# A change to a kernel

A Trainium2 kernel in raw Bass. Each change is traced through the code before it is run; then its result is given, and at the end why.

## The inputs

From the reference program:

~~~python
kernel_name = 'mk_hybrid_d1_jaxref_r4_37da21'
~~~

The reference program's inputs, by name, type and shape:

~~~text
L0_attn_a_x: float32 [2, 2048, 256]
L0_attn_a_Wqkv: float32 [256, 192]
L0_attn_a_Wout: float32 [64, 256]
L0_attn_a_bout: float32 [256]
L0_attn_b_Wq: float32 [256, 256]
L0_attn_b_bq: float32 [256]
L0_attn_b_Wk: float32 [256, 256]
L0_attn_b_bk: float32 [256]
L0_attn_b_Wv: float32 [256, 256]
L0_attn_b_bv: float32 [256]
L0_attn_b_Wo: float32 [256, 256]
L0_attn_b_bo: float32 [256]
L0_ffn_ln_gamma: float32 [256]
L0_ffn_ln_beta: float32 [256]
L0_ffn_abel_w: float32 [256, 256]
L0_ffn_abel_b: float32 [256]
L0_ffn_moe_gate_w: float32 [256, 8]
L0_ffn_moe_gate_b: float32 [8]
L0_ffn_ew1: float32 [8, 256, 512]
L0_ffn_eb1: float32 [8, 512]
L0_ffn_ew2: float32 [8, 512, 256]
L0_ffn_eb2: float32 [8, 256]
L0_ffn_gens: float32 [3, 256, 256]
L0_ffn_gc_w: float32 [512, 1]
L0_ffn_gc_b: float32 [1]
~~~

## The kernel

This version passes the check below. Parts that the changes do not touch are left out, as marked.

~~~python
from collections import namedtuple
from contextlib import ExitStack
import concourse.bass as bass
from concourse import mybir
F32, F32R, BF16, I32 = mybir.dt.float32, mybir.dt.float32r, mybir.dt.bfloat16, mybir.dt.int32
ACT, ALU, AX = mybir.ActivationFunctionType, mybir.AluOpType, mybir.AxisListType
P = 128
EPS = 1e-5
BANK = 512
LOWEST = -3.0e38
Early = namedtuple("Early", "first_rows rows_of choose locate turn raise_ residual route logits rank turn_rows")
Stage = namedtuple("Stage", "sync gpsimd vector scalar tensor norm statistics early")
def build(nc, d, out):
    B, N, C = d["L0_attn_a_x"].shape
    HD = d["L0_attn_a_Wout"].shape[0]
    E, _, H = d["L0_ffn_ew1"].shape
# ... lines 17 to 20 left out
    NT = T // P
    BT = N // P
    KC = C // P
    HC = H // P
    GT = BANK // P
    NG = NT // GT
# ... lines 27 to 35 left out
    with ctx:
# ... lines 37 to 59 left out
        ew2 = sb("ew2", [P, HC, E, C])
# ... lines 61 to 78 left out
        onesb = sb("onesb", [P, P], BF16)
# ... lines 80 to 93 left out
        bank = ctx.enter_context(nc.psum_tensor("bank", [P, 8, BANK], F32))
# ... lines 95 to 103 left out
        class Arena:
            def __init__(self, flat):
                self.flat, self.at = flat, 0
            def take(self, *shape, dt=F32, rows=P):
# ... lines 108 to 113 left out
                assert self.at <= self.flat.shape[1], self.at
# ... lines 115 to 129 left out
        HH = HC // 2
        FOLDS = E
        def half(n):
            return n // 2, slice(n % 2 * HH, (n % 2 + 1) * HH)
        def turn_half(pe, n, b):
            e, hs = half(n)
            for c in range(KC):
                for h in range(HH):
                    last = pe.transpose(bank[:, b, (c * HH + h) * P:(c * HH + h + 1) * P],
                                        ew2[:, hs.start + h, e, c * P:(c + 1) * P], ident[:])
            return last
        def fold_half(pe, b, turned, rotation):
            for h in range(HH):
                for c in range(KC):
                    last = pe.matmul(bank[:, b, h * C:(h + 1) * C], turned[:, c, h * P:(h + 1) * P], rotation[:, c, :],
                                     start=(c == 0), stop=(c == KC - 1))
            return last
        def f32r(view):
            return view.bitcast(F32R)
        def psum(b, n=1):
            return bank[:, b:b + n, :].rearrange("p a b -> p (a b)")
        def copy(eng, o, i, scale=1.0):
            return eng.activation(o, i, ACT.Copy, scale=scale)
        def raised(eng, o, i):
            return eng.activation(o, i, ACT.Copy, bias=1.0)
        def weights():
# ... lines 156 to 208 left out
            with nc.Block() as block:
                @block.sync
                def _(sp):
# ... lines 212 to 222 left out
                    assert len(small) == 11
# ... lines 224 to 243 left out
                    for c in range(HC):
                        sp.dma_start(ew2[:, c, :, :], d["L0_ffn_ew2"][:, c * P:(c + 1) * P, :].rearrange("e p h -> p e h")
# ... lines 246 to 250 left out
                def _(pool):
                    n = 0
                    def then(ins):
                        nonlocal n
                        n += 1
                        ins.then_inc(order, 1)
                        pool.wait_ge(order, n)
# ... lines 258 to 287 left out
                    pool.memset(onesb[:], 1.0).then_inc(consts, 1)
# ... lines 289 to 294 left out
                    def then(ins):
                        nonlocal n
                        n += 1
                        ins.then_inc(dve, 1)
                        v.wait_ge(dve, n)
# ... lines 300 to 390 left out
                def _(act):
                    act.dma_start(gens, d["L0_ffn_gens"].rearrange("m (c p) j -> p m c j", p=P)).then_inc(w_gens, 16)
                    for m in range(NROT):
                        act.wait_ge(AT_ps, m + 1)
                        copy(act, AT[:, m], bank[:, m, :].rearrange("p (c j) -> p c j", c=KC)).then_inc(AT_ok, 1)
                    for m in range(NROT):
                        act.wait_ge(A3_ps, m + 1)
                        copy(act, A3[:, m], bank[:, m, :].rearrange("p (c j) -> p c j", c=KC)).then_inc(A3_ok, 1)
                    for m in range(NROT):
                        act.wait_ge(A3T_ps, m + 1)
                        copy(act, AT[:, m], bank[:, NROT + m, :].rearrange("p (c j) -> p c j", c=KC)).then_inc(A3T_ok, 1)
                    act.wait_ge(s_ok, 1)
                    s = act.value_load(sqi[0:1, 0:1], min_val=1, max_val=24)
                    with act.Fori(0, s) as i:
                        for m in range(NROT):
                            act.wait_ge(sq_T, i * NROT + (m + 1))
                            copy(act, AT[:, m], bank[:, m, :].rearrange("p (c j) -> p c j", c=KC)).then_inc(ET_ok, 1)
                    for q in range(2):
                        act.wait_ge(rot_T, q + 1)
                        copy(act, AT[:, 0], bank[:, 0, :].rearrange("p (c j) -> p c j", c=KC)).then_inc(rot_TS, 1)
                    act.wait_ge(at_ps, 1)
                    copy(act, wa[:], bank[:, 0, :].rearrange("p (c j) -> p c j", c=KC), C ** -0.5).then_inc(at_ok, 1)
                    act.wait_ge(at_ps, 2)
                    copy(act, woT, bank[:, 1, :].rearrange("p (c j) -> p c j", c=KC)).then_inc(at_ok, 1)
                    act.wait_ge(at_ps, 3)
                    copy(act, wvo[:], bank[:, 2, :].rearrange("p (c j) -> p c j", c=KC)).then_inc(at_ok, 1)
                    act.wait_ge(eb2_T, 1)
                    copy(act, eb2T, bank[:, 0, 0:KC * E].rearrange("p (c e) -> p c e", c=KC)).then_inc(eb2_TS, 1)
                @block.tensor
                def _(pe):
# ... lines 421 to 485 left out
                    pe.matmul(bank[:, 7, 0:C + E], onesb[0:2 * QROW + 1, :], abbp[:], start=False, stop=True).then_inc(abw_ps, 1)
# ... lines 487 to 508 left out
        def after(eng, semaphore, value):
            if not isinstance(value, int) or value >= 1:
                eng.wait_ge(semaphore, value)
# ... lines 512 to 561 left out
        def context():
# ... lines 563 to 577 left out
            ew2T = [fa.take(KC, HH * P) for _ in range(2)]
            fold_T, fold_TS, fold_Y, fold_ok = sem("fold_T"), sem("fold_TS"), sem("fold_Y"), sem("fold_ok")
            high1 = [fa.take(KC, H) for _ in range(2)]
            rest1 = [fa.take(KC, H) for _ in range(2)]
            rest2 = [fa.take(HH, C) for _ in range(4)]
# ... lines 583 to 587 left out
            assert FOLDS == NG
            with nc.Block() as block:
                @block.sync
                def _(sp):
                    sp.dma_start(turning, R.rearrange("p c j -> p (c j)")).then_inc(st_high, 16)
                    for e in range(E):
# ... lines 594 to 596 left out
                        sp.dma_start(low2[e // 2][:, e % 2 * HH * C:(e % 2 + 1) * HH * C], rest2[e % 4].rearrange("p h c -> p (h c)")
                                     ).then_inc(st2[e % 4], 16)
                        if e % 2:
                            sp.dma_start(high2[e // 2].rearrange("p (h c) -> p h c", h=HC), ew2[:, :, e // 2, :]).then_inc(st_high, 16)
# ... lines 601 to 612 left out
                def _(v):
# ... lines 614 to 618 left out
                    def rest_second(n):
                        e, hs = half(n)
                        v.wait_ge(fold_ok, n + 1)
                        after(v, st2[n % 4], 16 * (n // 4))
                        v.tensor_tensor(rest2[n % 4], bank[:, FY[n % 2], :].rearrange("p (h c) -> p h c", h=HH), ew2[:, hs, e, :],
# ... lines 624 to 664 left out
                def _(act):
                    def turn(n):
                        act.wait_ge(fold_T, n + 1)
                        after(act, fold_Y, n - 1)
                        copy(act, ew2T[n % 2].rearrange("p c h -> p (c h)"), bank[:, 2, :]).then_inc(fold_TS, 1)
                    def high_first(e, o, signal):
                        for c in range(KC):
                            copy(act, f32r(o[:, c]), ew1[:, c, e, :]).then_inc(signal, 1)
                    def folded(n):
                        e, hs = half(n)
                        act.wait_ge(fold_Y, n + 1)
                        copy(act, f32r(ew2[:, hs, e, :]), bank[:, FY[n % 2], :].rearrange("p (h c) -> p h c", h=HH)).then_inc(fold_ok, 1)
                    for g in range(NG + 1):
                        if g < NG:
# ... lines 679 to 681 left out
                            copy(act, lnT[u].rearrange("p c n -> p (c n)"), psum(0, 2)).then_inc(lnT_ok, 1)
# ... lines 683 to 685 left out
                        if g >= 1:
# ... lines 687 to 689 left out
                            copy(act, qT[0:HD, h * BANK:(h + 1) * BANK], bank[0:HD, 5, :]).then_inc(vq_ok, 1)
                            act.wait_ge(ksh_ok, h + 1)
                            copy(act, vs[u], bank[:, 4, :].rearrange("p (t x) -> p t x", t=GT)[:, :, HD:2 * HD]).then_inc(vq_ok, 1)
# ... lines 693 to 698 left out
                    for b in range(B):
                        act.wait_ge(m_ps, b + 1)
                        copy(act, ctxm[0:HD, b, :], bank[0:HD, b, 0:C], HD ** -0.5).then_inc(m_ok, 1)
                @block.tensor
                def _(pe):
# ... lines 704 to 706 left out
                    def fold(n):
                        pe.wait_ge(fold_TS, n + 1)
                        after(pe, rest2_ok, n - 1)
                        fold_half(pe, FY[n % 2], ew2T[n % 2], R).then_inc(fold_Y, 1)
# ... lines 711 to 749 left out
        def mixture(r):
# ... lines 751 to 764 left out
            run = [a.take(E, dt=BF16) for _ in range(2)]
# ... lines 766 to 768 left out
            ones, total = rt.take(NT), rt.take(E)
            done = rt.take(E, dt=I32)
            z, gate, shut = ([rt.take(GT) for _ in range(2)] for _ in range(3))
            zz, gw2 = ([rt.take(GT, 2) for _ in range(2)] for _ in range(2))
            BYP = GT - 1
            dg = Arena(work[:, T - 2 * 3 * BYP * P:T])
            assert rt.at <= T - 2 * 3 * BYP * P
            dg = [dg.take(3 * BYP, P) for _ in range(2)]
            ntile, tincl, ends = rt.take(E), rt.take(E), rt.take(E)
            cmpn, cmpt, weight = rt.take(E, NT), rt.take(SLOTS, E - 1), rt.take(SLOTS, E - 1)
            tf, row, used = rt.take(SLOTS), rt.take(SLOTS), rt.take(SLOTS)
            late = Arena(work[:, T - 2304:T])
            assert rt.at <= T - 2304 or r == 1
            late_R, late_T = late.take(KC, C), late.take(KC, HH * P)
            late_rest = [late.take(HH, C) for _ in range(2)]
            RING = 4
            x = Arena(flat(xh))
            x.take(2 * 2 * (KC + HC) * P)
            xr = [x.take(CW) for _ in range(RING)]
            xrT = [rows[:, u, :, 0:KC * P] for u in range(2)]
            hid = [x.take(H) for _ in range(2)]
            hidT = [rows[:, u, :, KC * P:] for u in range(2)]
            yr = [x.take(CW) for _ in range(RING)]
            junk = x.take(C)
            back = [x.take(1, dt=I32) for _ in range(RING)]
# ... lines 794 to 801 stand in the diff
            if r == 0:
                att_ps, x1_ok = s("att_ps"), s("x1")
                fold_T, fold_TS, fold_Y, fold_ok, rest_ok = s("fold_T"), s("fold_TS"), s("fold_Y"), s("fold"), s("fold_rest")
                turning_ld, late_high = s("rotation_loaded"), s("late_high_stored")
                late_st = [s(f"late_low{k}_stored") for k in range(2)]
            nb_ok, xh_ok, res_ok = s("nb"), s("xh"), s("res")
            xT_ps, xT_ok, ab_ps, gelu_ok, lg_ok = s("xT_ps"), s("xT"), s("dense_ps"), s("gelu"), s("logits")
            cnt_ok, rank_ps, pos_ok, slot_ok, rows_ok = (s("cnt"), s("rank_ps"), s("pos"), s("slot"), s("rows"))
            run_ok, d_ok, ed_ok = s("run"), s("d"), s("ed")
            zab_ok = s("zab")
            lg_ps = s("logits_ps")
            tables_ok, padded, scat = s("tables"), s("padded"), s("scattered")
            TAILS, TEXP, TROW, DONE = range(1, 5)
            x_ld = [s(f"x_loaded{k}") for k in range(RING)]
            y_st = [s(f"y_scattered{k}") for k in range(RING)]
            past = r * SLOTS
            spot_ok, back_ok, zy_ok, y_ok = loop_sems["spot"], loop_sems["back"], loop_sems["zy"], loop_sems["y"]
            xrT_ps, xhigh_ok, xrT_ok, up_ps, hid_ok = (loop_sems["xrT_ps"], loop_sems["xhigh"], loop_sems["xrT"], loop_sems["up_ps"],
                                                       loop_sems["hid"])
            hidT_ps, hhigh_ok, hidT_ok, dn_ps = loop_sems["hidT_ps"], loop_sems["hhigh"], loop_sems["hidT"], loop_sems["down_ps"]
            low_ld = s("weights_loaded")
            bias_ps, bias_ok = s("bias_ps"), s("bias")
            WEIGHTS = 48 if r == 1 else 32
            spilled = [s(f"spilled{k}") for k in range(4)]
            BACK = 32 * NG // 4
            RETURNED = ((xs, xs_out), (ab, ab_out)) if r == 1 else ((xs, xs_out),)
            if r == 1:
                y_ld = [(spilled[k], BACK + 32 * NG // 4) for k in range(RING)]
                z_ok, ez_ok, gate_ok, x2_ok, o_st = s("z"), s("ez"), s("gate"), s("x2"), s("stored")
                xe_ps, xe_ok = s("first_xT_ps"), s("first_xT")
                dg_ok, mix_ps, last_ok = s("diagonals"), s("mix_ps"), s("last_tile")
            FIRST = 2 * RING - 1
            ROUNDS = 2
            PASS = ROUNDS * RING
            TURNS = (SLOTS - 1 - FIRST) // PASS
            HALF = GT // 2
# ... lines 838 to 844 stand in the diff
            step_of = {g: p for p, g in enumerate(ORDER)}
            assert all(step_of[g] < step_of[g + 4] for g in range(NG - 4))
            if r == 0:
                place = [xh[:, tiles(g), :] for g in range(NG)]
            else:
                place = [xh[:, tiles(q), :] if q is not None else work[:, T:T + GT * CW].rearrange("p (t c) -> p t c", t=GT)
                         for q in (6, 7, None, 0, 1, 2, 3, 5)]
            def since(eng, semaphore, value):
                if not isinstance(value, int) or value >= 1:
                    eng.wait_ge(semaphore, past + value)
            def over_tiles(eng, step=None, run=None):
                run = run or (lambda tiles: [step(*t) for t in tiles])
                run([(j, j % RING, j // RING) for j in range(FIRST)])
                with eng.Fori(0, TURNS) as i:
                    run([(i * PASS + k, k % RING, i * ROUNDS + k // RING) for k in range(FIRST, FIRST + PASS)])
                run([(j, j % RING, j // RING) for j in range(TAIL, SLOTS)])
            def is_last(j):
                return isinstance(j, int) and j == SLOTS - 1
            def statistics(v, g):
                if r == 0:
                    v.wait_ge(att_ps, g + 1)
                    for h in range(2):
                        x2 = xs[:, g * GT + 2 * h:g * GT + 2 * h + 2, :].rearrange("p t c -> p (t c)")
# ... lines 868 to 882 left out
            def then(v, ins):
                order.count_one(ins)
                order.settle(v)
# ... lines 886 to 892 left out
            def choose(v, g):
# ... lines 894 to 907 left out
                v.tensor_tensor(run[(g + 1) % 2], run[g % 2], csum, ALU.add).then_inc(run_ok, 1)
                v.wait_ge(run_ok, g + 1)
            def locate(v, g):
                v.wait_ge(rank_ps, g + 1)
                pos = lg[g % 2]
                v.tensor_tensor(pos, ranks,
                                ebase[:].unsqueeze(1).to_broadcast([P, GT, E]), ALU.add).then_inc(pos_ok, 1)
                v.wait_ge(pos_ok, g + 1)
                then(v, v.tensor_tensor(mine, oh[:, :, tiles(g), :], pos.unsqueeze(1).to_broadcast([P, 2, GT, E]), ALU.mult))
                then(v, v.tensor_reduce(posf, mine, AX.X, ALU.add))
                v.tensor_copy(slot[:, :, tiles(g)], posf).then_inc(slot_ok, 1)
            def rows_of(v, g):
                normalise(v, g)
            def choose_first(v, g):
                if g == 0:
                    then(v, v.memset(run[0], 0.0))
                choose(v, g)
            def first_rows(v):
                normalise(v, EARLY_GROUPS)
            def vector(v):
                def dense_gate(g):
                    v.wait_ge(gelu_ok, step_of[g] + 1)
                    for t in range(g * GT, (g + 1) * GT):
                        after(v, zab_ok, GT * step_of[g] + t - g * GT)
                        v.scalar_tensor_tensor(prod, ab[:, t, :], 1.0, gcw[:, 1, :], ALU.mult, ALU.mult,
                                               accum_out=zab[:, t:t + 1]).then_inc(zab_ok, 1)
                def rest_late(n):
                    e, hs = half(FOLDS + n)
                    v.wait_ge(fold_ok, n + 1)
                    after(v, late_st[n % 2], 16 * (n // 2))
                    v.tensor_tensor(late_rest[n % 2], bank[:, fold_bank(n), :].rearrange("p (h c) -> p h c", h=HH), ew2[:, hs, e, :],
                                    ALU.subtract).then_inc(rest_ok, 1)
                LATE = {NG - 4: (0,), NG - 3: (1,), NG - 2: (2, 3)} if r == 0 else {NG - 3: (0,), NG - 2: (1,), NG - 1: (2, 3)}
                assert NG == 8
                if r == 0:
                    then(v, v.memset(run[0], 0.0))
                    statistics(v, 0)
                    statistics(v, 1)
                    normalise(v, 0)
                    statistics(v, 2)
                    normalise(v, 1)
                    statistics(v, 3)
                else:
                    normalise(v, EARLY_GROUPS + 1)
                for g in range(EARLY_GROUPS, NG):
                    choose(v, g)
                    if g == EARLY_GROUPS:
                        locate(v, g)
                    if g + 2 < NG:
                        normalise(v, g + 2)
                    if r == 0 and g + 4 < NG:
# ... lines 959 to 972 stand in the diff
                then(v, v.tensor_tensor(cmpn, cols(total, NT), steps[:].unsqueeze(1).to_broadcast([P, E, NT]), ALU.is_gt))
                then(v, v.tensor_reduce(ntile, cmpn, AX.X, ALU.add))
                then(v, v.tensor_tensor_scan(tincl, ones[:, 0:E], ntile, 0.0, ALU.mult, ALU.add))
                sx = cols(sidx[:], E - 1)
                then(v, v.tensor_tensor(cmpt, sx, tincl[:, 0:E - 1].unsqueeze(1).to_broadcast([P, SLOTS, E - 1]), ALU.is_ge))
                then(v, v.tensor_reduce(texpf, cmpt, AX.X, ALU.add))
                v.tensor_copy(texp, texpf).then_inc(tables_ok, 1)
                then(v, v.tensor_tensor(weight, cmpt, ntile[:, 0:E - 1].unsqueeze(1).to_broadcast([P, SLOTS, E - 1]), ALU.mult))
                then(v, v.tensor_reduce(row, weight, AX.X, ALU.add))
                then(v, v.tensor_tensor(row, sidx[:], row, ALU.subtract))
                then(v, v.tensor_scalar(tf, texpf, float(REGION), float(-E * REGION), ALU.mult, ALU.add))
                then(v, v.scalar_tensor_tensor(row, row, float(P), tf, ALU.mult, ALU.add))
                then(v, v.tensor_scalar(used, sidx[:], tincl[:, E - 1:E], None, ALU.is_lt))
                then(v, v.tensor_tensor(row, row, used, ALU.mult))
                then(v, v.tensor_scalar(row, row, float(E * REGION), None, ALU.add))
                v.tensor_copy(trow, row).then_inc(tables_ok, 1)
                v.tensor_scalar(done, tincl, 1.0, float(past), ALU.max, ALU.add).then_inc(tables_ok, 1)
                v.wait_ge(ed_ok, 1)
                then(v, v.tensor_scalar(wts[:, :, 0], dtop, 1.0, None, ALU.add))
                then(v, v.reciprocal(wts[:, :, 0], wts[:, :, 0]))
# ... lines 993 to 1002 stand in the diff
                    since(v, up_ps, j - 1)
                    q = xrT[k % 2]
                    v.scalar_tensor_tensor(f32r(q[:, 1]), bank[:, k % 2, 0:C], 1.0, q[:, 0], ALU.add, ALU.subtract).then_inc(xrT_ok, 1)
                def route_back(j, k, turn):
                    b = k % RING
                    after(v, y_st[b], 16 * turn)
                    e = texpf[:, j:j + 1] if isinstance(j, int) else texpf[:, bass.ds(j, 1)]
                    v.scalar_tensor_tensor(spot[b], xr[b][:, C + 1:], -2.0 * P * b, xr[b][:, C:C + 1], ALU.max, ALU.add
                                           ).then_inc(spot_ok, 1)
                    v.wait_ge(spot_ok, past + j + 1)
                    v.scalar_tensor_tensor(back[b], xr[b][:, C + 1:], e, spot[b], ALU.not_equal, ALU.add
                                           ).then_inc(back_ok, 1)
                def results_part(j, k, turn):
                    e = v.value_load(texp[0:1, j:j + 1] if isinstance(j, int) else texp[0:1, bass.ds(j, 1)],
                                     min_val=0, max_val=E - 1)
                    v.wait_ge(dn_ps, past + j + 1)
                    after(v, y_st[k], 16 * turn)
                    v.tensor_tensor(yr[k][:, 0:C], bank[:, 6 + k % 2, 0:C], bias[:, bass.ds(e, 1), :], ALU.add).then_inc(y_ok, 1)
                def gate_part(j, k):
                    v.wait_ge(y_ok, past + j + 1)
                    since(v, zy_ok, j)
                    y = yr[k % RING]
                    v.scalar_tensor_tensor(junk, y[:, 0:C], 1.0, gcw[:, 0, :], ALU.mult, ALU.mult,
# ... lines 1026 to 1096 left out
                    for t in range(h * GT, (h + 1) * GT):
                        for k in range(2):
                            pool.indirect_dma_start(out=xg, out_offset=bass.IndirectOffsetOnAxis(ap=slot[:, k, t:t + 1], axis=0),
                                                    in_=place[h][:, t - h * GT, :], in_offset=None).then_inc(scat, 16)
                    if r == 1 and h + 4 < NG:
                        nrm.roots(pool, h + 4)
                pool.wait_ge(tables_ok, TROW)
                pool.wait_ge(padded, 16 * E)
                pool.wait_ge(scat, 16 * 2 * NT)
                def fetch(j):
                    at = pool.value_load(trow[0:1, j:j + 1], min_val=0, max_val=E * REGION)
                    pool.dma_start(xr[j % RING], xg[bass.ds(at, P), :]).then_inc(x_ld[j % RING], 16)
                for j in range(RING):
                    fetch(j)
                for j in range(SLOTS):
                    if j + RING < SLOTS:
                        pool.wait_ge(back_ok, past + j + 1)
                        fetch(j + RING)
                    pool.wait_ge(zy_ok, past + j + 1)
                    pool.wait_ge(back_ok, past + j + 1)
                    pool.indirect_dma_start(out=yg, out_offset=bass.IndirectOffsetOnAxis(ap=back[j % RING], axis=0),
                                            in_=yr[j % RING], in_offset=None).then_inc(y_st[j % RING], 16)
            def sync(sp):
                def spill(p):
# ... lines 1121 to 1126 stand in the diff
                    after(sp, low_ld, WEIGHTS * e)
                    sp.wait_ge(spilled[e % 4], 32 * (e // 4 + 1 if r == 0 else 2))
                    sp.wait_ge(zab_ok, GT * (step_of[e] + 1))
                    sp.dma_start(low1_in[:, e].rearrange("p c h -> p (c h)"), low1[e]).then_inc(low_ld, 16)
                    sp.dma_start(low2_in[:, e].rearrange("p h c -> p (h c)"), low2[e]).then_inc(low_ld, 16)
                    if r == 1:
                        sp.dma_start(ew2[:, :, e, :], high2[e].rearrange("p (h c) -> p h c", h=HC)).then_inc(low_ld, 16)
                assert E == NG
                EARLY = 2
                def store_fold(n):
                    e, hs = half(FOLDS + n)
                    sp.wait_ge(rest_ok, n + 1)
                    sp.dma_start(low2[e][:, hs.start * C:hs.stop * C], late_rest[n % 2].rearrange("p h c -> p (h c)")).then_inc(late_st[n % 2], 16)
                for p in range(NG):
                    if r == 0 and p == NG // 2 - 1:
                        sp.wait_ge(att_ps, NG)
                        sp.dma_start(late_R.rearrange("p c j -> p (c j)"), turning).then_inc(turning_ld, 16)
# ... lines 1144 to 1157 stand in the diff
                        for k in range(2):
                            sp.wait_ge(late_st[k], 16 * LATE_FOLDS // 2)
                    fetch_weights(e)
                if r == 0:
                    sp.wait_ge(fold_ok, LATE_FOLDS)
                    for e in range(FOLDS // 2, E):
                        sp.dma_start(high2[e].rearrange("p (h c) -> p h c", h=HC), ew2[:, :, e, :]).then_inc(late_high, 16)
                sp.wait_ge(tables_ok, DONE)
                for g in range(NG):
                    if g < E - 1:
                        sp.wait_ge(dn_ps, sp.value_load(done[0:1, g:g + 1], min_val=past + 1, max_val=past + SLOTS))
                    else:
                        sp.wait_ge(dn_ps, past + SLOTS)
                    sp.wait_ge(spilled[g % 4], BACK + 16 * len(RETURNED) * (g // 4))
                    for o, i in RETURNED:
                        sp.dma_start(o[:, tiles(g), :].rearrange("p t c -> p (t c)"), i[g]).then_inc(spilled[g % 4], 16)
                for k in range(RING):
                    sp.wait_ge(y_st[k], 16 * len(range(k, SLOTS, RING)))
                if r == 0:
                    sp.wait_ge(late_high, 16 * (E - FOLDS // 2))
                    for k in range(4):
                        sp.wait_ge(spilled[k], BACK + 16 * NG // 4)
                y = yg[0:2 * T, :].rearrange("(t p k) c -> p t (k c)", p=P, k=2)
# ... lines 1181 to 1185 left out
                    o = out.rearrange("b (n p) c -> p (b n) c", p=P)
                    for g in range(NG):
                        sp.wait_ge(x2_ok, 2 * (g + 1))
                        sp.wait_ge(last_ok, 3 * (g + 1))
                        sp.dma_start(o[:, tiles(g), :], xs[:, tiles(g), :]).then_inc(o_st, 16)
                    sp.wait_ge(o_st, 16 * NG)
            def residual(act, g):
                act.wait_ge(xh_ok, GT * (g + 1))
                for t in range(GT):
                    act.activation(xs[:, g * GT + t, :], xs[:, g * GT + t, :], ACT.Identity, scale=c1[g % 2][:, t:t + 1],
                                   bias=nb[g % 2][:, 0, t:t + 1]).then_inc(res_ok, 1)
            def raise_first(act, g, c):
                act.wait_ge(xe_ps, KC * g + c + 1)
                raised(act, xT[0][:, c, :], bank[:, 7, :]).then_inc(xe_ok, 1)
            def logits_first(act, g):
                act.wait_ge(lg_ps, g + 1)
                after(act, slot_ok, g - 1)
                copy(act, lg[g % 2], ranks).then_inc(lg_ok, 1)
            def scalar(act):
                def turned_late(n):
                    act.wait_ge(fold_T, n + 1)
                    after(act, fold_Y, n)
                    copy(act, late_T.rearrange("p c h -> p (c h)"), bank[:, 0, :]).then_inc(fold_TS, 1)
                def folded_late(n):
                    e, hs = half(FOLDS + n)
                    act.wait_ge(fold_Y, n + 1)
                    copy(act, f32r(ew2[:, hs, e, :]), bank[:, fold_bank(n), :].rearrange("p (h c) -> p h c", h=HH)).then_inc(fold_ok, 1)
                for p in range(NG + 1):
                    g = ORDER[p] if p < NG else None
                    if p < NG:
                        act.wait_ge(xT_ps, p + 1)
                        after(act, ab_ps, p - 1)
# ... lines 1218 to 1223 stand in the diff
                    if p >= 1:
# ... lines 1225 to 1242 stand in the diff
                    raised(act, f32r(xrT[k % 2][:, 0]), bank[:, k % 2, 0:C]).then_inc(xhigh_ok, 1)
                def step(j, k, turn):
                    act.wait_ge(up_ps, past + j + 1)
                    since(act, hidT_ps, j - 1)
                    act.activation(hid[k % 2], bank[:, 2 + k % 2, :], ACT.Gelu).then_inc(hid_ok, 1)
                    if not is_last(j):
                        high_x(j + 1, k + 1)
                    act.wait_ge(hidT_ps, past + j + 1)
                    since(act, dn_ps, j - 1)
                    copy(act, f32r(hidT[k % 2][:, 0]), bank[:, 4 + k % 2, :]).then_inc(hhigh_ok, 1)
                high_x(0, 0)
                over_tiles(act, step)
                for g in range(NG) if r == 1 else ():
                    act.wait_ge(z_ok, g + 1)
                    act.activation(z[g % 2], z[g % 2], ACT.Exp, scale=-1.0).then_inc(ez_ok, 1)
                    act.wait_ge(gate_ok, 2 * (g + 1))
                    for t in range(BYP):
                        after(act, mix_ps, 2 * (g - 2) + t // HALF + 1)
                        parts = (gw2[g % 2][:, t, 0:1], gw2[g % 2][:, t, 1:2], shut[g % 2][:, t:t + 1])
                        for k, part in enumerate(parts):
                            last = copy(act, dg[g % 2][:, 3 * t + k, :], ident[:], part)
                        if t % HALF == HALF - 1 or t == BYP - 1:
                            last.then_inc(dg_ok, 1)
# ... lines 1266 to 1277 left out
            def turn_first(pe, g, c):
# ... lines 1279 to 1282 left out
                else:
                    after(pe, pos_ok, g)
# ... lines 1285 to 1292 left out
            def rank(pe, g):
                pe.wait_ge(cnt_ok, g + 1)
                after(pe, run_ok, g)
                after(pe, pos_ok, g)
                if g + 1 < EARLY_GROUPS:
                    pe.wait_ge(xe_ok, KC * (g + 1) + 1)
                o = ranks
                pe.matmul(o, tri[:], cnt[g % 2], start=True, stop=False, skip_group_check=True)
                pe.matmul(o, onesb[:], run[g % 2].unsqueeze(1).to_broadcast([P, GT, E]), start=False, stop=False,
                          skip_group_check=True)
                for t in range(GT - 1):
                    m = GT - 1 - t
                    last = pe.matmul(o[:, t + 1:, :], onesb[:], cnt[g % 2][:, t:t + 1, :].to_broadcast([P, m, E]),
                                     start=False, stop=(t == GT - 2), skip_group_check=True)
                last.then_inc(rank_ps, 1)
            def tensor(pe):
                def attend(g):
                    after(pe, x1_ok, 2 * g)
                    for t in range(GT):
                        last = pe.matmul(bank[:, t // 2, (t % 2) * C:(t % 2 + 1) * C],
                                         qT[:, (g * GT + t) * P:(g * GT + t + 1) * P], ctxm[:, g * B // NG, :],
                                         start=True, stop=True)
                    last.then_inc(att_ps, 1)
                def turn_late(n):
                    after(pe, fold_TS, n)
# ... lines 1318 to 1329 stand in the diff
                    after(pe, lg_ok, g)
                    for t in range(GT):
                        last = times(pe, logits[:, t, :], xT[step_of[g] % 2], t, slice(C, C + E))
                    last.then_inc(lg_ps, 1)
                def dense(p):
                    pe.wait_ge(xT_ok, p + 1)
                    after(pe, gelu_ok, p)
                    for t in range(GT):
                        last = times(pe, bank[:, 4 + t // 2, t % 2 * C:(t % 2 + 1) * C], xT[p % 2], t, slice(0, C))
                    last.then_inc(ab_ps, 1)
                if r == 0:
                    attend(0)
                    attend(1)
                    attend(2)
                chosen = []
                for p in range(NG + 1):
                    routed = p < NG and ORDER[p] >= EARLY_GROUPS
                    if p < NG and (r == 0 or p >= 1):
# ... lines 1348 to 1353 stand in the diff
                        rank(pe, chosen.pop())
                    if routed:
                        route(ORDER[p])
                    if chosen:
                        rank(pe, chosen.pop())
                    if routed:
# ... lines 1360 to 1387 stand in the diff
                pe.wait_ge(tables_ok, TEXP)
                def expert(j):
                    return pe.value_load(texp[0:1, j:j + 1] if isinstance(j, int) else texp[0:1, bass.ds(j, 1)],
                                         min_val=0, max_val=E - 1)
                def split(o, rows, chunks, high, low, stop):
                    for c in chunks:
                        hi, lo = (f32r(rows[:, q, c * P:(c + 1) * P]) for q in range(2))
                        pe.matmul(o, hi, f32r(high(c)), start=(c == 0), stop=False)
                        pe.matmul(o, hi, f32r(low(c)), start=False, stop=False)
                        last = pe.matmul(o, lo, f32r(high(c)), start=False, stop=(stop and c == chunks[-1]))
                    return last
                def turn_x(j, k, turn):
                    pe.wait_ge(x_ld[k % RING], turn * 16 + 16)
                    since(pe, xrT_ok, j - 1)
                    for c in range(KC):
                        last = pe.transpose(bank[:, k % 2, c * P:(c + 1) * P], xr[k % RING][:, c * P:(c + 1) * P], ident[:])
                    last.then_inc(xrT_ps, 1)
                def up(j, k, e, load):
                    pe.wait_ge(low_ld, e * WEIGHTS + WEIGHTS)
                    pe.wait_ge(xrT_ok, past + j + 1)
                    since(pe, hid_ok, j - 1)
                    o = bank[:, 2 + k % 2, :]
                    split(o, xrT[k % 2], range(KC), lambda c: ew1[:, c, bass.ds(e, 1), :], lambda c: low1_in[:, bass.ds(e, 1), c, :], True
# ... lines 1411 to 1422 left out
                def down_part(k, e, some):
                    o = bank[:, 6 + k % 2, 0:C]
                    return split(o, hidT[k % 2], some, lambda c: ew2[:, c, bass.ds(e, 1), :],
# ... lines 1426 to 1429 left out
                def run_tiles(run):
                    if isinstance(run[0][0], int) and run[0][0] == 0:
# ... lines 1432 to 1434 left out
                    for j, k, turn in run:
# ... lines 1436 to 1449 left out
                over_tiles(pe, run=run_tiles)
# ... lines 1451 to 1467 left out
        def attention(after_it):
# ... lines 1469 to 1478 left out
            for later in (flat(ab), flat4(ew2)):
# ... lines 1480 to 1490 left out
            assert w.at <= SMALL
# ... lines 1492 to 1501 left out
            NR = NT
            EARLY, EARLY_FROM = 3, NR - 4
# ... lines 1504 to 1506 left out
            assert KC * C == BANK and KC == 2
# ... lines 1508 to 1543 left out
            def vector(v):
# ... lines 1545 to 1643 left out
                for n in range(NR + 1):
# ... lines 1645 to 1647 left out
                    if EARLY_FROM < n <= EARLY_FROM + EARLY:
# ... lines 1649 to 1685 left out
                    if EARLY_FROM - 1 <= n < EARLY_FROM + EARLY - 1:
# ... lines 1687 to 1703 left out
            def scalar(act):
# ... lines 1705 to 1707 left out
                def high_keys(g, c):
                    act.wait_ge(lnT_ps, KC * g + c + 1)
                    copy(act, f32r(keys[:, g % GB, 0, c]), bank[:, key_bank(g, c), :]).then_inc(khigh_ok, 1)
# ... lines 1711 to 1714 left out
                def high_values(g, h):
                    act.wait_ge(v_ps, 2 * g + h + 1)
                    copy(act, f32r(values[:, g % GB, 0, h * GT // 2:(h + 1) * GT // 2, :].rearrange("p t c -> p (t c)")),
                         bank[:, value_bank(g, h), :]).then_inc(vhigh_ok, 1)
                def high_shares(n, some):
                    for c in range(n % BT // GT + 1)[some]:
# ... lines 1721 to 1724 left out
                        copy(act, f32r(shares[:, k % 2, 0, 0:wd]), bank[:, 4 + k % 2, 0:wd]).then_inc(phigh_ok, 1)
# ... lines 1726 to 1732 left out
                for q in (WA, WVO):
                    copy(act, f32r(whigh[:, WHIGH + q]), flat(weights_in[q])).then_inc(whigh_ok, 1)
# ... lines 1735 to 1742 left out
                for n in range(NR + 1):
                    g, q = ahead(n)
                    early = n - EARLY_FROM if EARLY_FROM <= n < EARLY_FROM + EARLY else None
# ... lines 1746 to 1758 left out
                    elif n < NR:
# ... lines 1760 to 1775 left out
                        if early is not None:
                            after_it.early.raise_(act, early, 1)
                            after_it.early.residual(act, early)
                            after_it.early.logits(act, early)
                    else:
                        high_shares(n - 1, slice(2, None))
            def tensor(pe):
# ... lines 1783 to 1807 left out
                def value_part(g, h):
# ... lines 1809 to 1812 left out
                    for t in range(h * GT // 2, (h + 1) * GT // 2):
# ... lines 1814 to 1817 left out
                        last = pe.matmul(o, onesb[0:2 * QROW + 1, :], vbp[:], start=False, stop=True, skip_group_check=True)
# ... lines 1819 to 1862 left out
                for n in range(NR + 1):
                    g, q = ahead(n)
                    early = n - EARLY_FROM if EARLY_FROM <= n < EARLY_FROM + EARLY else None
# ... lines 1866 to 1880 left out
                    elif n < NR:
# ... lines 1882 to 1895 left out
                        if EARLY_FROM < n <= EARLY_FROM + EARLY:
# ... lines 1897 to 1962 left out
~~~

## The check

Each version is built for the chip and then run in the instruction-level simulator with its race detector on. The run must end, and the outputs must be finite and agree with the reference within bounds. A version can fail by a data race, a semaphore race, a deadlock, NaN or inf, wrong values, a read of memory that it has not written, or a refusal by the build. The simulator fills memory that was never written with NaN and refuses most reads of bytes that still belong to an earlier tile.

## Change 1, to the kernel above

~~~diff
--- before.py
+++ after.py
@@ -794,8 +794,9 @@
             spot = [x.take(1) for _ in range(RING)]
             assert RING == DUMPS
             LATE_FOLDS = 2 * E - FOLDS if r == 0 else 0
-            ALONG = 3
-            fold_bank = lambda n: 7 if n >= ALONG and n % 2 else 1
+            ALONG = NG // 2
+            assert r == 1 or LATE_FOLDS == 2 * ALONG
+            fold_bank = lambda n: 6 if n % 2 else 1
             cb = Arena(flat(xh))
             res = [cb.take(GT, 2 * CW).rearrange("p t (k c) -> p t k c", k=2) for _ in range(RING)]
             s = lambda name: sem(f"m{r}_" + name)
@@ -838,7 +839,8 @@
             assert GT == 4
             TAIL = FIRST + TURNS * PASS
             ranks = bank[:, 7, 0:GT * E].rearrange("p (t e) -> p t e", t=GT)
-            logits = bank[:, 6 if r == 0 else 1, 0:GT * E].rearrange("p (t e) -> p t e", t=GT)
+            logits = bank[:, 7 if r == 0 else 1, (GT * E if r == 0 else 0):(2 * GT * E if r == 0 else GT * E)].rearrange("p (t e) -> p t e", t=GT)
+            total_ps = bank[:, 7, 2 * GT * E:2 * GT * E + E] if r == 0 else bank[:, 6, 0:E]
             tiles = lambda g: slice(g * GT, (g + 1) * GT)
             EARLY_GROUPS = 3 if r == 1 else 0
             ORDER = [3, 0, 4, 1, 5, 2, 6, 7] if r == 1 else list(range(NG))
@@ -959,14 +961,16 @@
                         statistics(v, g + 4)
                     if r == 1 and g == EARLY_GROUPS:
                         statistics(v, NG - 1)
+                    if r == 0 and g > ALONG:
+                        rest_late(2 * (g - ALONG) - 1)
                     if g > EARLY_GROUPS:
                         locate(v, g)
+                    if r == 0 and g >= ALONG:
+                        rest_late(2 * (g - ALONG))
                     for p in LATE.get(g, ()):
                         dense_gate(ORDER[p])
-                    if r == 0 and g >= NG - 2:
-                        rest_late(g - NG + 2)
                 v.wait_ge(rank_ps, NG + 1)
-                then(v, v.tensor_copy(total, bank[:, 6, 0:E]))
+                then(v, v.tensor_copy(total, total_ps))
                 then(v, v.tensor_tensor(ends, total, ebase[:], ALU.add))
                 v.tensor_copy(tails, ends).then_inc(tables_ok, 1)
                 then(v, v.memset(ones, 1.0))
@@ -993,10 +997,8 @@
                 then(v, v.tensor_tensor(wts[:, :, 1], dtop, wts[:, :, 0], ALU.mult))
                 for p in range(NG // 2, NG):
                     dense_gate(ORDER[p])
-                    if r == 0:
-                        rest_late(2 + p - NG // 2)
-                for n in range(2 + NG // 2, LATE_FOLDS):
-                    rest_late(n)
+                if r == 0:
+                    rest_late(LATE_FOLDS - 1)
                 v.wait_ge(zab_ok, NT)
                 def copy_x(j, k, turn):
                     v.wait_ge(xhigh_ok, past + j + 1)
@@ -1121,6 +1123,9 @@
                     g = ORDER[p]
                     sp.wait_ge(res_ok, GT * (g + 1))
                     sp.dma_start(xs_out[g], xs[:, tiles(g), :].rearrange("p t c -> p (t c)")).then_inc(spilled[g % 4], 16)
+                    if r == 0 and p > ALONG:
+                        store_fold(2 * (p - ALONG - 1))
+                        store_fold(2 * (p - ALONG) - 1)
                     sp.wait_ge(gelu_ok, p + 1)
                     sp.dma_start(ab_out[g], ab[:, tiles(g), :].rearrange("p t c -> p (t c)")).then_inc(spilled[g % 4], 16)
                 def fetch_weights(e):
@@ -1144,14 +1149,13 @@
                     spill(p)
                     if 0 <= p - (3 if r == 0 else 5) < EARLY:
                         fetch_weights(p - (3 if r == 0 else 5))
-                    if r == 0 and p >= NG - 2:
-                        store_fold(p - NG + 2)
                 sp.wait_ge(tables_ok, TAILS)
                 for e in range(E):
                     at = sp.value_load(tails[0:1, e:e + 1], min_val=e * REGION, max_val=e * REGION + T)
                     sp.dma_start(xg[bass.ds(at, P), :], zero[:]).then_inc(padded, 16)
-                for n in range(2, LATE_FOLDS):
-                    store_fold(n)
+                if r == 0:
+                    for n in range(LATE_FOLDS - 2, LATE_FOLDS):
+                        store_fold(n)
                 sp.wait_ge(x_ld[RING - 1], 16)
                 for e in range(EARLY, E):
                     if r == 0 and e == FOLDS // 2:
@@ -1218,6 +1222,10 @@
                         raised(act, xT[p % 2].rearrange("p c n -> p (c n)"), psum(2, 2)).then_inc(xT_ok, 1)
                     if p < NG and g >= EARLY_GROUPS:
                         residual(act, g)
+                    if r == 0 and p > ALONG:
+                        folded_late(2 * (p - ALONG - 1))
+                        turned_late(2 * (p - ALONG) - 1)
+                    if p < NG and g >= EARLY_GROUPS:
                         act.wait_ge(lg_ps, g + 1)
                         after(act, slot_ok, g - 1)
                         copy(act, lg[g % 2], logits).then_inc(lg_ok, 1)
@@ -1225,18 +1233,14 @@
                         act.wait_ge(ab_ps, p)
                         act.activation(ab[:, tiles(ORDER[p - 1]), :].rearrange("p t c -> p (t c)"), psum(4, 2), ACT.Gelu
                                        ).then_inc(gelu_ok, 1)
-                    if r == 0 and p >= NG - ALONG:
-                        if p > NG - ALONG:
-                            folded_late(p - NG + ALONG - 1)
-                        turned_late(p - NG + ALONG)
+                    if r == 0 and p > ALONG:
+                        folded_late(2 * (p - ALONG) - 1)
+                    if r == 0 and ALONG <= p < NG:
+                        turned_late(2 * (p - ALONG))
                 act.wait_ge(d_ok, NG)
                 act.activation(dtop, dtop, ACT.Exp).then_inc(ed_ok, 1)
                 act.wait_ge(bias_ps, 1)
                 copy(act, bias.rearrange("p e c -> p (e c)"), psum(2, 4)).then_inc(bias_ok, 1)
-                for n in range(ALONG, LATE_FOLDS):
-                    if n + 1 < LATE_FOLDS:
-                        turned_late(n + 1)
-                    folded_late(n)
                 def high_x(j, k):
                     act.wait_ge(xrT_ps, past + j + 1)
                     since(act, up_ps, j - 1)
@@ -1318,12 +1322,7 @@
                     turn_half(pe, FOLDS + n, 0).then_inc(fold_T, 1)
                 def fold_late(n):
                     pe.wait_ge(fold_TS, n + 1)
-                    if n > ALONG:
-                        pe.wait_ge(rest_ok, n - 1)
-                    else:
-                        after(pe, rest_ok, n)
-                    if fold_bank(n) == 7:
-                        pe.wait_ge(pos_ok, NG)
+                    after(pe, rest_ok, n - 1)
                     fold_half(pe, fold_bank(n), late_T, late_R).then_inc(fold_Y, 1)
                 def route(g):
                     pe.wait_ge(xT_ok, step_of[g] + 1)
@@ -1348,6 +1347,9 @@
                         turn_rows(pe, p)
                     if r == 0 and p + 3 < NG:
                         attend(p + 3)
+                    if r == 0 and p > ALONG:
+                        fold_late(2 * (p - ALONG - 1))
+                        turn_late(2 * (p - ALONG) - 1)
                     if p >= 2:
                         dense(p - 1)
                     if p == 1:
@@ -1360,28 +1362,23 @@
                         chosen.append(ORDER[p])
                     if p == 1:
                         dense(0)
-                    if r == 0 and p == NG - ALONG:
+                    if r == 0 and p == ALONG:
                         pe.wait_ge(x1_ok, 2 * NG)
                         pe.wait_ge(turning_ld, 16)
                         turn_late(0)
-                    if r == 0 and NG - ALONG < p < NG:
-                        fold_late(p - NG + ALONG - 1)
-                        turn_late(p - NG + ALONG)
+                    if r == 0 and ALONG < p < NG:
+                        fold_late(2 * (p - ALONG) - 1)
+                        turn_late(2 * (p - ALONG))
                 pe.wait_ge(run_ok, NG)
                 pe.wait_ge(lg_ok, NG)
-                pe.matmul(bank[:, 6, 0:E], onesb[:], run[NG % 2], start=True, stop=True).then_inc(rank_ps, 1)
+                pe.matmul(total_ps, onesb[:], run[NG % 2], start=True, stop=True).then_inc(rank_ps, 1)
                 if r == 0:
-                    fold_late(ALONG - 1)
-                    turn_late(ALONG)
+                    fold_late(LATE_FOLDS - 1)
                 pe.wait_ge(xT_ok, NG)
                 pe.wait_ge(gelu_ok, NG)
                 for e in range(E):
                     last = pe.matmul(bank[:, 2 + e // 2, e % 2 * C:(e % 2 + 1) * C], sel[:, e, :], eb2p[:], start=True, stop=True)
                 last.then_inc(bias_ps, 1)
-                for n in range(ALONG, LATE_FOLDS):
-                    if n + 1 < LATE_FOLDS:
-                        turn_late(n + 1)
-                    fold_late(n)
                 pe.wait_ge(bias_ok, 1)
                 if r == 0:
                     pe.wait_ge(fold_ok, LATE_FOLDS)
~~~

### Trace

1. The diff, hunk by hunk (r = 0: E = NG = FOLDS = 8, LATE_FOLDS = 8).
- Constants: `ALONG` goes from 3 to 4. `fold_bank` goes from banks 1/7 to 1/6.
- PSUM: r = 0 `logits` moves from bank 6 to bank 7, columns 32..63. `ranks` stays in bank 7, columns 0..31. New `total_ps` is bank 7, columns 64..71 (r = 1: still bank 6).
- Vector loop: `rest_late(2*(g-4)-1)` comes before `locate` for g > 4, and `rest_late(2*(g-4))` after it for g >= 4, both ahead of the LATE `dense_gate` calls. The old call at g >= 6 goes.
- Vector tail: only `rest_late(7)` remains.
- `spill`: for p > 4, two `store_fold` calls sit between the xs and ab stores.
- Sync loop: the old `store_fold` at p >= 6 goes. After the padding stores, folds 6 and 7 are stored.
- Scalar: folded/turned halves are spread over p = 4..8; the tail loop goes.
- Tensor: `fold_late` waits `after(pe, rest_ok, n - 1)`. Folds and turns are spread over p = 4..8, and fold 7 follows the total; the tail loop goes.

2. Constants. For r = 0, `LATE_FOLDS == 2 * ALONG` is 8 == 8. For r = 1 the first clause holds. Bank 7 columns 64..71 fit within 512. Build-time checks close.

3. Fold pipeline between tensor and scalar. PE p = 4 ends with `turn_late(0)` (fold_T 1), and ACT p = 4 ends with `turned_late(0)` (fold_TS 1). PE p = 5 runs fold 0 (fold_Y 1) and turn 1, which needs fold_TS 1. ACT p = 5 raises xT 5, then folds 0 and turns 1 (fold_T 2, fold_Y 1). PE then runs dense(4), route(5), rank(4), fold 1, turn 2. ACT copies the logits, runs gelu(4), then folded 1 and turned 2. At p = 8 PE runs fold 6 and turn 7, and fold 7 comes after the total; ACT has folded 6, turned 7, folded 7. Counts on fold_T, fold_TS, fold_Y and fold_ok each reach 8. No cycle between these two engines.

4. Fold bank reuse. `fold_late(2)` writes bank 1 after rest_ok >= 1, which is `rest_late(0)`; that itself waited fold_ok 1, so ACT's read is finished too. `fold_late(3)` waits rest_ok >= 2, `rest_late(1)`. Each pair is ordered by two-apart counting. Bank 0 holds the turned half: turn(n) waits fold_TS n, ACT's read of the previous turn, and the first turn waits `x1_ok, 2 * NG`. These close.

5. Does sharing bank 7 disturb the accumulation bits? `rank` issues all its matmuls in one run on the PE, and route's run is separate, so no second `start=True` falls inside the rank group. The Trainium skill's PSUM page states that matmuls complete in program order and that a first matmul clears bits, not data. The sums are safe.

6. Is bank 7 free of two engines at once? At p = 3 the PE runs route(3) and then rank(2). After lg_ps 4, ACT runs `copy(act, lg[g % 2], logits)` once slot_ok >= 2. `rank(2)` waits cnt_ok 3, run_ok 2 and pos_ok 2; none of these is signalled by ACT's copy of logits 3. So the PE's write of columns 0..31 and ACT's read of columns 32..63 are unordered. The Trainium skill's PSUM page says that two engines in one bank and quadrant collide even on disjoint columns. Likewise route(3) against `locate(1)`: route waits only xT_ok 4 and lg_ok 3, and the lg copy of group 2 required only slot_ok 1. This suspicion stays open as a possible bank conflict, dependent on timing and on how the detector treats disjoint columns.

7. Vector against sync, the ring of two `late_rest` buffers. `rest_late(n)` waits `after(v, late_st[n % 2], 16 * (n // 2))`: n = 0 and n = 1 wait for nothing, n = 2 needs late_st[0] >= 16. The printed increment of late_st is in `store_fold`.
Vector by hand:
- g = 4: choose, normalise(6), locate(4), rest_late(0), then LATE[4] = (0,), so dense_gate(0). zab_ok reaches 4.
- g = 5: choose, normalise(7), rest_late(1), locate(5), rest_late(2), and only then LATE[5] = (1,), dense_gate(1). zab_ok would reach 8.

8. Sync by hand, from the loop `for p in range(NG)`.
- p = 0..2: spills without folds, as `p > ALONG` is false.
- p = 3: `sp.wait_ge(att_ps, NG)`, the late_R load, spill(3), then `0 <= p - 3 < EARLY` with EARLY = 2 gives fetch_weights(0). It waits `zab_ok, GT * (0 + 1)` = 4, met by dense_gate(0) at vector g = 4.
- p = 4: spill(4); `4 > 4` is false, so no store_fold. Then fetch_weights(1), which waits `sp.wait_ge(zab_ok, GT * (step_of[e] + 1))` = 8.
- p = 5: spill(5) would be the first to call store_fold(0) and store_fold(1).

9. Do steps 7 and 8 meet? Sync at p = 4 needs zab_ok 8. The increments come from `dense_gate`, four per group, so 8 needs dense_gate(1). That stands behind rest_late(2) on the vector queue. rest_late(2) needs late_st[0] >= 16, from store_fold(0), which stands behind fetch_weights(1) on the sync queue. Vector waits for sync and sync waits for vector. Could another path store fold 0? The later `store_fold` calls take n = 6 and 7, after the loop. Could zab_ok be 8 sooner? `after(v, zab_ok, GT * step_of[g] + t - g * GT)` counts exactly four per group in step order, so no. The removed code had rest_late(0) and (1) at g = 6 and 7, neither needing a store; the first to need one came after the loop, when sync had left fetch_weights(1). The cycle is new and independent of timing.

10. What the stall holds up. The other engines run some way further. PE `fold_late(4)` at p = 7 waits rest_ok 3, which is rest_late(2), and stops there. Nothing there can free either engine.

11. Remaining places. The total matmul waits lg_ok 8 and run_ok 8, and its columns are disjoint from ranks. Its write may meet `locate(7)` reading bank 7: the same kind of possible conflict as step 6. The tail stores of folds 6 and 7 match rest_ok 7 and 8, and would close if reached.

12. Weighing. Two faults stand: the possible bank-7 overlaps, which depend on timing and detector granularity, and the wait cycle of step 9, which no schedule of r = 0 escapes. The certain one ranks first. The forecast is that the run stops with vector at rest_late(2) and sync at fetch_weights(1); a bank conflict reported earlier is the main alternative.

Verdict before the run: it deadlocks (chance of passing: 4 in 100).

### Result

The version failed with a data race.

~~~text
PsumBankConflict: PSUM bank conflict (core 0): DVE READ(bank) and the earlier PE WRITE(bank) both use PSUM bank 7, partitions 0-31, and nothing orders them: the earlier instruction is PE instruction #570 and engine DVE is only synchronized with PE instructions through #562.
Prior Instruction I-11365 :  PE Matmult out=[dt.float32@bank_set+3640:[[4096, 128], [1, 8]]] in=[dt.float32@abw_set+520:[[528, 128], [1, 8]], dt.float32@work_set+6016:[[7168, 128], [1, 128]]] start_tensor_calc=False stop_tensor_calc=True tile_size=(128, 128) tile_position=(0, 0)  update:S[m0_logits_ps]++1
Current Instruction I-5728 : DVE TensorTensor wait:S[m0_rank_ps]>=1 out=[dt.float32@work_set+6432:[[7168, 128], [1, 32]]] in=[dt.float32@bank_set+3584:[[4096, 128], [1, 32]], dt.float32@ebase_set:[[8, 128], [0, 4], [1, 8]]] op=AluOpType.add  update:S[m0_pos]++1
~~~

## Trying a fix

Step 6 found this fault. PE #570 closes `route(1)` at bank 7 column 56 (3640 - 3584); the DVE read is `locate(0)`, synchronized only through #562. The patch orders bank 7's users. Step 9's separate wait cycle is also cut, by placing `dense_gate` ahead of the even `rest_late`.

~~~diff
--- before.py
+++ after.py
@@ -966,8 +966,8 @@
                     if g > EARLY_GROUPS:
                         locate(v, g)
+                    for p in LATE.get(g, ()):
+                        dense_gate(ORDER[p])
                     if r == 0 and g >= ALONG:
                         rest_late(2 * (g - ALONG))
-                    for p in LATE.get(g, ()):
-                        dense_gate(ORDER[p])
                 v.wait_ge(rank_ps, NG + 1)
                 then(v, v.tensor_copy(total, total_ps))
@@ -1296,4 +1296,6 @@
                 last.then_inc(lg_ps, 1)
             def rank(pe, g):
+                if r == 0 and g >= 1:
+                    pe.wait_ge(lg_ok, min(g + 2, NG))
                 pe.wait_ge(cnt_ok, g + 1)
                 after(pe, run_ok, g)
@@ -1326,4 +1328,6 @@
                     fold_half(pe, fold_bank(n), late_T, late_R).then_inc(fold_Y, 1)
                 def route(g):
+                    if r == 0:
+                        after(pe, pos_ok, g if g < 2 else g - 1)
                     pe.wait_ge(xT_ok, step_of[g] + 1)
                     after(pe, lg_ok, g)
@@ -1371,4 +1375,6 @@
                         turn_late(2 * (p - ALONG))
                 pe.wait_ge(run_ok, NG)
+                if r == 0:
+                    pe.wait_ge(pos_ok, NG)
                 pe.wait_ge(lg_ok, NG)
                 pe.matmul(total_ps, onesb[:], run[NG % 2], start=True, stop=True).then_inc(rank_ps, 1)
~~~

`route` now follows the last issued rank's `locate`, `rank` follows ACT's copy of the newest logits, and the total follows `locate(7)`; ACT and DVE reads are ordered through the PE. `dense_gate(1)` brings zab_ok to 8 before `rest_late(2)` waits for `store_fold(0)`. Counts through p = 8 close by hand. The main risks are a wait in a left-out line and bank 6 or bank 1 passing from the last folds to the expert loop. Chance of passing: 77 in 100.

The patched version passed the check.

The patched version passes, so the waits order bank 7's users in the simulator; it was not run on a chip. It cures the conflict and keeps `logits` and the total in bank 7 and the folds in banks 1 and 6. It gives up the overlap of `route` with `locate`, and of `rank` with the logits copy. No run tested the `dense_gate` move alone, so the wait cycle rests on the trace. The forecast's left-out waits remain unseen.

## Why change 1 failed

The deciding rule is in the message and the Trainium skill's PSUM page: two engines may not touch one bank and quadrant at once, even on disjoint columns. Before the change, r = 0 logits were in bank 6 and ranks in bank 7, so `route` needed no wait on `pos_ok`. On a chip, accesses that overlapped would raise `PSUM_COLLISION` and could read wrong data (not run).

The trace in hindsight. Step 6 found the fault's kind but left it "dependent on timing and on how the detector treats disjoint columns". The page it cited had already settled disjoint columns, and no semaphore orders the pair. It also began at p = 3 and skipped p = 1, where the first conflict is.

Step 12 repeated that the overlaps "depend on timing and detector granularity", which is false of the missing order, and then ranked wrongly. The stall of steps 7 to 9 lies at vector g = 5, long after group 0, so the conflict is met first.

The wait cycle itself traces correctly from the printed lines, but it was not run. In the patched version `dense_gate(1)` comes before `rest_late(2)`, so `fetch_weights(1)` gets its zab_ok 8 and sync goes on to `store_fold(0)`. The total of step 11 against `locate(7)`, likewise not run, is ordered there by `pe.wait_ge(pos_ok, NG)`.

To carry over. When a change moves a PSUM result into a bank that other engines use, check each pair of accesses by two different engines, two reads included, from the first trip on, by bank and quadrant rather than column. Rank an unordered pair by when it is first reached, ahead of a stall that comes in a later trip.
